# A change to a kernel

A Trainium2 kernel in raw Bass. Each change is traced through the code before it is run; then its result is given, and at the end why.

## The inputs

From the reference program:

~~~python
kernel_name = 'mk_adaln_d1_jaxref_r4_f7cf9a'
~~~

The reference program's inputs, by name, type and shape:

~~~text
L0_attn_x: float32 [4, 1024, 512]
L0_attn_ln1_g: float32 [512]
L0_attn_ln1_b: float32 [512]
L0_attn_ln2_g: float32 [512]
L0_attn_ln2_b: float32 [512]
L0_attn_tm_w: float32 [512]
L0_attn_tm_u: float32 [512]
L0_attn_tm_mu_r: float32 [512]
L0_attn_tm_mu_k: float32 [512]
L0_attn_tm_mu_v: float32 [512]
L0_attn_tm_Wr: float32 [512, 512]
L0_attn_tm_Wk: float32 [512, 512]
L0_attn_tm_Wv: float32 [512, 512]
L0_attn_tm_Wout: float32 [512, 512]
L0_attn_cm_mu_r: float32 [512]
L0_attn_cm_mu_k: float32 [512]
L0_attn_cm_Wr: float32 [512, 512]
L0_attn_cm_Wk: float32 [512, 512]
L0_attn_cm_Wv: float32 [512, 512]
L0_ffn_Wr: float32 [8, 512]
L0_ffn_Wg: float32 [8, 352, 512]
L0_ffn_Wu: float32 [8, 352, 512]
L0_ffn_Wd: float32 [8, 512, 352]
L0_ffn_Wsg: float32 [704, 512]
L0_ffn_Wsu: float32 [704, 512]
L0_ffn_Wsd: float32 [512, 704]
L0_c: float32 [4, 512]
L0_wmod: float32 [512, 3072]
~~~

## The kernel

This version passes the check below. Parts that the changes do not touch are left out, as marked.

~~~python
import math
from contextlib import ExitStack
import concourse.bass as bass
from concourse import mybir
ALU = mybir.AluOpType
ACT = mybir.ActivationFunctionType
AX = mybir.AxisListType
F32 = mybir.dt.float32
F32R = mybir.dt.float32r
I32 = mybir.dt.int32
P = 128
D = 512
C = D // P
B, T = 4, 1024
N = B * T
NT = N // P
TPB = T // P
EPS = 1e-5
E = 8
F = 352
FK = -(-F // P)
# ... lines 22 to 29 left out
SPLIT = 19
LAG = 4
# ... lines 32 to 40 left out
LN_1E8 = 18.420680743952367
# ... lines 42 to 46 left out
        self.sem = sem
        self.at = {name: i + 1 for i, name in enumerate(names)}
# ... lines 49 to 56 left out
    def __init__(self, pair, offset, count, first=0):
        self.pair, self.offset, self.count, self.first = pair, offset, count, first
# ... lines 59 to 67 left out
    def only(self, n):
        return self.pair is None and self.n == n
# ... lines 70 to 77 left out
ROUTED0 = 2 * SPLIT
# ... lines 79 to 150 left out
class Shelf:
    def __init__(self, nc, at):
        self.nc, self.at = nc, at
    def put(self, name, shape, dt=F32):
# ... lines 155 to 162 stand in the diff
    with eng.Fori(0, (high - low) // 2) as k:
        for j in range(2):
            body(Tile(k, low + j, NT))
    for t in range(high, JOIN):
        body(Tile(None, t, NT))
# ... lines 168 to 189 left out
def in_turn(*stages):
    def body(t):
        for stage_of, lag in stages:
            s = t.back(lag)
            if s.real():
                stage_of(s)
    lags = [lag for _, lag in stages]
    return max(0, -min(lags)), max(0, max(lags)), body
# ... lines 198 to 207 left out
        for stage_of, lag in stages:
# ... lines 209 to 212 left out
def build(nc, io, out):
    x_d = io["x"].rearrange("b t d -> (b t) d")
    out_d = out.rearrange("b t d -> (b t) d")
    def scratch(name, shape, dt=F32):
        return nc.dram_tensor(name, shape, dt).ap()
    mod_d = scratch("mod_rows", [B, 6 * D])
# ... lines 219 to 221 left out
    h3_d = scratch("h3_rows", [N, D])
# ... lines 223 to 226 left out
    with ctx:
        def sem(name):
            return ctx.enter_context(nc.semaphore(name))
# ... lines 230 to 233 left out
        def flat(ap):
            return ap.rearrange("p a b -> p (a b)")
        psum = [ctx.enter_context(nc.psum_tensor(f"bank{i}", [P, D], F32)) for i in range(8)]
# ... lines 237 to 254 left out
        vecs = consts.put("vecs", [P, 9, C])
# ... lines 256 to 259 left out
        G1, B1, G2, B2, MUR, MUK, MUV, MUR2, MUK2 = range(9)
        logits = consts.put("logits", [P, NT, 8])
        wrt = consts.put("wrt", [P, C, 8])
        wrt_hl = consts.put("wrt_hl", [P, C, 16], F32R)
        wrt_hi, wrt_lo = wrt_hl[:, :, 0:8], wrt_hl[:, :, 8:16]
# ... lines 265 to 280 stand in the diff
        mod1 = first.put("mod1", [P, B, 2, D])
        h_t = first.put("h_t", [P, 2, D])
        hh = first.put("hh", [P, 2, D])
# ... lines 284 to 290 stand in the diff
        z_t = stage[1][:, 0:D]
        sk_t = stage[1][:, D:2 * D]
        vk_t = stage[1][:, 2 * D:3 * D]
        rw_t = stage[1][:, 3 * D:4 * D]
# ... lines 295 to 300 stand in the diff
        zero_rows = first.put("zero_rows", [P, D])
# ... lines 302 to 305 left out
        mv1h = first.put("mv1h", [P, 2, 2])
# ... lines 307 to 315 stand in the diff
        for i in range(2):
            gu_hi.append(second.put(f"gu{i}_hi", [P, C, GU], F32R))
            gu_in.append(Shelf(nc, second.at).put(f"gu{i}_in", [P, C, GU]))
            gu_lo.append(second.put(f"gu{i}_lo", [P, C, GU], F32R))
# ... lines 320 to 332 left out
        second.at = max(second.at, w1_at + 8 * 4 * C * D + 4 * (2 * D + D + 8 * D))
# ... lines 334 to 345 left out
        sc_rows = second.put("sc_rows", [P, 2, D])
# ... lines 347 to 390 left out
        base = fourth.put("base", [P, NT, D])
# ... lines 392 to 402 left out
        steps_below = temp.put("steps_below", [P, NJ, E])
# ... lines 404 to 411 stand in the diff
        cb_out = raw[1][:, 0:4 * D].rearrange(by_pair, s=2, a=2)
        vec_in = sem("vec_in")
# ... lines 414 to 420 stand in the diff
        gb_in = sem("gb_in")
        x_in = pair_of_sems("x_in")
# ... lines 423 to 443 left out
        sc_out = pair_of_sems("sc_out")
        sc_last_in = pair_of_sems("sc_last_in")
        sc_last_out = sem("sc_last_out")
# ... lines 447 to 453 left out
        const_pool = sem("const_pool")
# ... lines 455 to 460 stand in the diff
        wsplit_lo = sem("wsplit_lo")
        lnx_vec = steps("lnx_vec", "stats", "moments")
        lnx_pool = steps("lnx_pool", "var", "rstd")
        lnh_vec = steps("lnh_vec", "scaled", "h", "stats", "moments")
# ... lines 465 to 512 left out
        route_vec = sem("route_vec")
# ... lines 514 to 530 left out
        SHARED_SPLITS = [("gu", 0), ("dn", 0), ("gu", 1), ("dn", 1)]
        SHARED_HI_STEP, SHARED_LO_STEP = [0, 2, 3, 4], [0, 3, 4, 5]
        def shared_split(part, i):
            return sh_split_lo, SHARED_SPLITS.index((part, i)) + 1
        def shared_halves(part, i):
            if part == "gu":
                return flat(gu_in[i][:]), flat(gu_hi[i][:]), flat(gu_lo[i][:])
# ... lines 538 to 546 stand in the diff
                pe.matmul(acc, act_hi[i], w_hi[i], start=(i == 0), stop=False)
                pe.matmul(acc, act_hi[i], w_lo[i], start=False, stop=False)
                last = pe.matmul(acc, act_lo[i], w_hi[i], start=False, stop=(i == chunks - 1))
            return last
        def chunks_of(ap, n=C):
            return [ap[:, c, :] for c in range(n)]
        def turn(pe, bank, rows):
            for c in range(C):
                last = pe.transpose(bank[:, c * P:(c + 1) * P], rows[:, c * P:(c + 1) * P], ident[:])
# ... lines 556 to 566 left out
        PS_LG = psum[3][:, F:F + 16]
        PS_RANK = psum[3][:, F + 16:F + 16 + (GT + 1) * E].rearrange("p (t e) -> p t e", e=E)
        def mod_t_ready(t):
            batch = t.n // TPB
            return mod_t_in[batch % 2], 16 * (batch // 2) + 16
# ... lines 572 to 580 stand in the diff
        PAD_ROWS_AT = len(GROUPS) * ROUTE_OPS + 3
        SHIFTS_AT = PAD_ROWS_AT + 35
# ... lines 583 to 593 left out
        def wait_a2(eng):
            eng.wait_ge(*lg_vec.done(NT - 1, "copied"))
            for p in range(2):
                eng.wait_ge(xres_out[p], 16 * (NT // 2))
                eng.wait_ge(h3_out[p], 16 * (NT // 2))
        def wait_routed(eng):
            for p in range(2):
                eng.wait_ge(ys_out[p], 16 * len(range(p, NU, 2)))
        PS_X, PS_G, PS_U, PS_H, PS_RT, PS_Y = psum[0], psum[1:3], psum[3:5], psum[5], psum[6], psum[7]
# ... lines 603 to 649 stand in the diff
                row = sp.snap(t.n * P) if t.pair is not None else t.n * P
                if t.back(2).real():
                    sp.wait_ge(*lnh_vec.done(t.back(2).n, "scaled"))
                sp.dma_start(x_t[:, t.p, :], x_d[bass.ds(row, P), :]).then_inc(x_in[t.p], 16)
# ... lines 654 to 662 left out
            def load_hin(t):
# ... lines 664 to 678 left out
            def first_x2(t):
# ... lines 680 to 683 left out
            def load_shared_gu(i):
                sp.dma_start(flat(gu_in[i][:]), io["sh_gu"][i]).then_inc(sw_in[i], 16)
            def shared_gate_up(t):
                if t.only(NT) or t.only(NT + 1):
# ... lines 688 to 694 stand in the diff
                sp.dma_start(dn_in[i][:, 0:whole, :],
                             io["sh_dn"][i][0:whole * P, :].rearrange("(k p) d -> p k d", p=P)).then_inc(sw_in[2 + i], 16)
                sp.dma_start(dn_in[i][0:F - whole * P, whole, :],
                             io["sh_dn"][i][whole * P:F, :]).then_inc(sw_in[2 + i], 16)
            def load_gb(batch):
                sp.dma_start(gb_t[:], mod_d[batch, 5 * D:6 * D].partition_broadcast(P)).then_inc(gb_in, 16)
# ... lines 701 to 752 left out
                sp.wait_ge(*base_vec.done(tile, "base"))
                sp.dma_start(xres_d[row:row + P, :], rs_t[:]).then_inc(rs_out, 16)
            def load_scattered(n):
                if n == 0:
                    sp.wait_ge(route_ones, 2)
                    sp.wait_ge(route_const, 4)
                if n >= 2:
                    sp.wait_ge(sc_out[n % 2], 32 * (n // 2))
                sp.wait_ge(h3_out[n % 2], 16 * (n // 2) + 16)
                sp.dma_start(sc_rows[:, n % 2, :], h3_d[n * P:(n + 1) * P, :]).then_inc(sc_in[n % 2], 16)
# ... lines 763 to 765 left out
            lead, _, channel_step = in_turn((load_mod, 0), (load_x2r, 0), (load_xr, 0), (load_shared, 0), (load_rs, LAG),
# ... lines 767 to 773 left out
            def time_step_and_gate_up(t):
                time_step(t)
# ... lines 776 to 782 stand in the diff
            for b in EARLY_BATCHES:
# ... lines 784 to 790 left out
            def load_gu(j):
                if j >= 2:
                    sp.wait_ge(*rw_lo_vec.done(j - 2, "gu_lo"))
                if j >= NJ:
                    load_raw_gu(sp, j % 2, io["sh_gu"][j - NJ])
                    return
                column = table_column(j)
                expert_of[j] = sp.value_load(eid[0:1, column:column + 1], min_val=0, max_val=E - 1)
                load_raw_gu(sp, j % 2, io["ex_gu"][bass.ds(expert_of[j], 1)].rearrange("a p c -> (a p) c"))
            def load_dn(j):
                if j >= 2:
                    sp.wait_ge(*rw_lo_vec.done(j - 2, "dn_lo"))
                if j >= NJ:
                    load_raw_dn(sp, j % 2, io["sh_dn"][j - NJ])
                else:
                    load_raw_dn(sp, j % 2, io["ex_dn"][bass.ds(expert_of[j], 1)].rearrange("a f d -> (a f) d"))
            def pad_rows(e):
                if e >= 2:
                    sp.wait_ge(pad_out[e % 2], 16 * (e // 2))
# ... lines 810 to 818 stand in the diff
            sp.wait_ge(*base_vec.done(FU - 1, "base"))
            sp.dma_start(xres_d[(FU - 1) * P:FU * P, :], rs_t[:]).then_inc(rs_out, 16)
            sp.wait_ge(pads_zero, 1)
# ... lines 822 to 841 stand in the diff
                first = sp.value_load(row_of_tile[0:1, column:column + 1], min_val=0,
                                      max_val=XS_ROWS - (P if is_single(j) else R))
                if k >= 2:
                    sp.wait_ge(*x_pe.done(k - 2, "turned"))
                sp.dma_start(ex_x[:, k % 2, :], xs_d[bass.ds(first + half * P, P), :]).then_inc(ex_in[k % 2], 16)
# ... lines 847 to 856 stand in the diff
                    sp.wait_ge(fb_in[n % 2], 16 * (n // 2))
                sp.dma_start(base[:, n, :], xres_d[n * P:(n + 1) * P, :]).then_inc(fb_in[n % 2], 16)
# ... lines 859 to 879 left out
            for n in range(2 * COMBINED_FIRST, NT):
                sp.wait_ge(*base_vec.done(n, "base"))
                sp.dma_start(out_d[n * P:(n + 1) * P, :], base[:, n, :]).then_inc(tail_out, 16)
# ... lines 883 to 886 left out
        def _(pool):
# ... lines 888 to 893 stand in the diff
            pool.memset(h1T[:, 1, :, P:P + 1], 0.0).then_inc(const_ready, 1)
            pool.wait_ge(const_pool, 2)
            pool.affine_select(out=ident[:], in_=ident[:], compare_op=ALU.not_equal, fill=1.0, base=0,
                               pattern=[[-1, P]], channel_multiplier=1).then_inc(const_ready, 1)
            pool.tensor_scalar(keep[:], keep_i[:], 0.0, None, ALU.is_gt).then_inc(const_ready, 1)
# ... lines 899 to 941 left out
            def scatter(n):
                pool.wait_ge(route_vec, (group_of(n) + 1) * ROUTE_OPS)
                pool.wait_ge(sc_in[n % 2], 16 * (n // 2) + 16)
                for k in range(2):
                    pool.indirect_dma_start(xs_d, bass.IndirectOffsetOnAxis(ap=slots[:, k, n:n + 1], axis=0),
                                            sc_rows[:, n % 2, :], None).then_inc(sc_out[n % 2], 16)
# ... lines 948 to 990 left out
            pool.iota(first_row_i[:, NPAIR:NJ, :], [[P, NSINGLE], [0, E]], base=0,
                      channel_multiplier=0).then_inc(table_const_i, 1)
            pool.wait_ge(table_const_i, 2)
# ... lines 994 to 1006 stand in the diff
            wait_routed(pool)
            for pair in range(NT // 2):
                for k, (rows, arrived) in enumerate(((cb_y1, y1_in), (cb_y2, y2_in))):
                    if pair >= 2:
                        pool.wait_ge(*(cb_vec.done(pair - 2, "both") if k else cb_act.done(pair - 2, "first")))
                    for a in range(2):
                        n = 2 * pair + a
                        pool.indirect_dma_start(rows[:, pair % 2, a, :], None, ys_d,
                                                bass.IndirectOffsetOnAxis(ap=out_slots[:, k, n:n + 1], axis=0)
# ... lines 1016 to 1030 stand in the diff
                    act.wait_ge(*mix_vec.done(t.back(1).n, "first_col"))
                for c in range(C):
                    last = act.activation(h1T[:, t.p, c, 1:P + 1], PS_T1[:, c * P:(c + 1) * P], ACT.Identity,
                                          bias=vecs[:, B1, c:c + 1], scale=vecs[:, G1, c:c + 1])
                last.then_inc(h1T_act.sem, 1)
            def mix_hi(t):
# ... lines 1037 to 1041 left out
            def sr(t):
# ... lines 1043 to 1046 left out
            def sk(t):
# ... lines 1048 to 1059 stand in the diff
                    act.wait_ge(*mix2_vec.done(t.back(1).n, "first_col"))
                for c in range(C):
                    last = act.activation(h2T[:, t.p, c, 1:P + 1], PS_T23[:, c * P:(c + 1) * P], ACT.Identity,
                                          bias=vecs[:, B2, c:c + 1], scale=vecs[:, G2, c:c + 1])
                last.then_inc(h2T_act.sem, 1)
# ... lines 1065 to 1176 left out
            def routed_x_hi(k):
                if k >= 2:
                    act.wait_ge(*u_pe.done(ROUTED0 + k - 2, "up"))
                else:
                    act.wait_ge(*u_pe.done(max(u for u in UNIT if UNIT[u].early and UNIT[u].x_slot == k), "up"))
                act.wait_ge(*x_pe.done(k, "turned"))
                act.activation(flat(ex_x_hi[k % 2]), PS_X[:], ACT.Copy).then_inc(x_act.sem, 1)
# ... lines 1184 to 1197 left out
                act.dma_start(ys_d[first:first + P, :], y_rows[:, k % 2, :]).then_inc(ys_out[k % 2], 16)
# ... lines 1199 to 1212 stand in the diff
                unit = UNIT[u]
# ... lines 1214 to 1226 left out
            def first_product(q):
# ... lines 1228 to 1236 left out
                for a in range(2):
                    n = 2 * q + a
                    last = act.activation(cb_out[:, p, a, :], cb_y1[:, p, a, :], ACT.Copy, scale=w1[:, n, :])
# ... lines 1240 to 1253 left out
                    store_y(NU - 2 + unit.half)
# ... lines 1255 to 1308 stand in the diff
            def x_moments(t):
                bridge(dve, 0, lnx_vec.done(t.n, "stats"))
# ... lines 1311 to 1316 stand in the diff
                                         ALU.mult).then_inc(lnh_vec.sem, 1)
            def h_of(t):
# ... lines 1319 to 1326 stand in the diff
                                         mod1[:, bass.ds(batch, 1), 0, :].rearrange("p a d -> p (a d)"), ALU.mult,
                                         ALU.add).then_inc(lnh_vec.sem, 1)
            def h_stats(t):
                dve.wait_ge(*lnh_vec.done(t.n, "h"))
                dve.bn_stats(st1h[:, t.p, :], h_t[:, t.p, :]).then_inc(lnh_vec.sem, 1)
            def h_moments(t):
                bridge(dve, 1, lnh_vec.done(t.n, "stats"))
                dve.bn_aggr(mv1h[:, t.p, :], st1h[:, t.p, :]).then_inc(lnh_vec.sem, 1)
            def hhat(t):
# ... lines 1336 to 1340 left out
            def first_col(t):
# ... lines 1342 to 1345 left out
            def mixes(t):
# ... lines 1347 to 1349 left out
                for m, mu in enumerate((MUR, MUK, MUV)):
                    for c in range(C):
                        last = dve.scalar_tensor_tensor(mix1[:, m, c, :], diff1[:, c, :], vecs[:, mu, c:c + 1],
                                                        h1T[:, t.p, c, 0:P], ALU.mult, ALU.add)
                last.then_inc(mix_vec.sem, 1)
            def mix_lo(t):
# ... lines 1356 to 1359 left out
            def z_of(t):
# ... lines 1361 to 1363 left out
                dve.tensor_tensor(z_t, PS_K[:], u_bc[:], ALU.add).then_inc(post_vec.sem, 1)
            def vk_of(t):
                dve.wait_ge(*rkv_pe.done(t.n, "v"))
                if t.back(1).real():
                    dve.wait_ge(*rw_pool.done(t.back(1).n, "rw"))
# ... lines 1369 to 1374 stand in the diff
            def x2_of(t):
# ... lines 1376 to 1386 stand in the diff
            def moments_2(t):
# ... lines 1388 to 1500 left out
                    dve.wait_ge(*base_vec.done(tile - 1, "base"))
# ... lines 1502 to 1699 left out
            def x_lo(k):
                dve.wait_ge(*x_act.done(k, "hi"))
                dve.tensor_tensor(flat(ex_x_lo[k % 2]), PS_X[:], flat(ex_x_hi[k % 2]).bitcast(F32),
                                  ALU.subtract).then_inc(x_vec.sem, 1)
# ... lines 1704 to 1709 left out
            def y_of_unit(k):
                if k >= 2:
                    dve.wait_ge(ys_out[k % 2], 16 * (k // 2))
                dve.wait_ge(*u_pe.done(ROUTED0 + k, "down"))
                dve.tensor_copy(y_rows[:, k % 2, :], PS_Y[:]).then_inc(y_row_vec.sem, 1)
# ... lines 1715 to 1722 stand in the diff
                hid_of(u)
                pieces(BEHIND_HID, u)
                if not unit.half:
                    if unit.n == FU:
# ... lines 1727 to 1732 stand in the diff
                if unit.k + 1 < NU:
                    x_lo(unit.k + 1)
# ... lines 1735 to 1744 left out
            def weighted(q):
# ... lines 1746 to 1748 left out
                for a in range(2):
                    last = dve.scalar_tensor_tensor(cb_out[:, p, a, :], cb_y2[:, p, a, :], w2[:, 2 * q + a, :],
# ... lines 1751 to 1792 left out
            hidlo_rows(UNITS - 1)
# ... lines 1794 to 1809 stand in the diff
                pe.wait_ge(*hh_vec.done(t.n, "hhat"))
                turn(pe, PS_T1, hh[:, t.p, :]).then_inc(t1_pe.sem, 1)
            def mixed_product(t, m, w, bank):
                return product(pe, bank[:], chunks_of(xm_hi[:, t.p, m]), chunks_of(xm_lo[:, t.p, m]),
                               chunks_of(hi[w]), chunks_of(lo[w]))
# ... lines 1815 to 1831 stand in the diff
                    pe.wait_ge(*rw_vec.done(t.back(1).n, "rw_lo"))
                pe.wait_ge(*rw_pool.done(t.n, "rw"))
                turn(pe, PS_TR, rw_t).then_inc(rw_pe.sem, 1)
# ... lines 1835 to 1844 stand in the diff
                    pe.wait_ge(*h2T_act.done(t.back(1).n, "h2T"))
# ... lines 1846 to 1852 left out
            def r2(t):
                if t.back(1).real():
# ... lines 1855 to 1860 stand in the diff
            def k2(t):
# ... lines 1862 to 1866 left out
                        chunks_of(lo["k2"])).then_inc(rk2_pe.sem, 1)
# ... lines 1868 to 1879 left out
                        chunks_of(lo["v2"])).then_inc(tk_pe.sem, 1)
# ... lines 1881 to 2033 left out
            def turn_rows(k):
                if k:
                    pe.wait_ge(*x_vec.done(k - 1, "lo"))
                pe.wait_ge(ex_in[k % 2], 16 * (k // 2) + 16)
                turn(pe, PS_X, ex_x[:, k % 2, :]).then_inc(x_pe.sem, 1)
# ... lines 2039 to 2048 stand in the diff
                if u == EARLY0 + 1:
# ... lines 2050 to 2077 left out
    io = {name: nc.dram_tensor("in_" + name, v.shape, mybir.dt.from_np(v.dtype), kind="ExternalInput").ap()
          for name, v in arrays.items()}
# ... lines 2080 to 2083 left out
~~~

## The check

Each version is built for the chip and then run in the instruction-level simulator with its race detector on. The run must end, and the outputs must be finite and agree with the reference within bounds. A version can fail by a data race, a semaphore race, a deadlock, NaN or inf, wrong values, a read of memory that it has not written, or a refusal by the build. The simulator fills memory that was never written with NaN and refuses most reads of bytes that still belong to an earlier tile.

## Change 1, to the kernel above

~~~diff
--- before.py
+++ after.py
@@ -155,8 +155,8 @@
         tensor = self.nc.alloc_sbuf_tensor_at(name, shape, dt, offset=self.at)
         self.at += -(-4 * math.prod(shape[1:]) // 32) * 32
         return tensor
-def time_mix(eng, lead, lag, body):
-    low = lag + 2 + lag % 2
+def time_mix(eng, lead, lag, body, low=None):
+    low = low or lag + 2 + lag % 2
     high = min(NT - lead, JOIN) // 2 * 2
     for t in range(-lead, low):
         body(Tile(None, t, NT))
@@ -265,16 +265,20 @@
         bridge_col = consts.put("bridge_col", [P, 4])
         W1 = ["r", "k", "v", "o"]
         W2 = ["r2", "k2", "v2"]
-        hi, lo = {}, {}
+        hi, lo, weight_in = {}, {}, {}
         w2_at = consts.at
         wmod = Shelf(nc, w2_at).put("wmod", [P, C, 6 * D])
         w2_shelf = Shelf(nc, w2_at)
         for w in W2:
-            hi[w], lo[w] = w2_shelf.put(f"w_{w}_hi", [P, C, D], F32R), w2_shelf.put(f"w_{w}_lo", [P, C, D], F32R)
+            hi[w] = w2_shelf.put(f"w_{w}_hi", [P, C, D], F32R)
+            weight_in[w] = Shelf(nc, w2_shelf.at).put(f"w_{w}_in", [P, C, D])
+            lo[w] = w2_shelf.put(f"w_{w}_lo", [P, C, D], F32R)
         w1_at = w2_shelf.at
         w1_shelf = Shelf(nc, w1_at)
         for w in W1:
-            hi[w], lo[w] = w1_shelf.put(f"w_{w}_hi", [P, C, D], F32R), w1_shelf.put(f"w_{w}_lo", [P, C, D], F32R)
+            hi[w] = w1_shelf.put(f"w_{w}_hi", [P, C, D], F32R)
+            weight_in[w] = Shelf(nc, w1_shelf.at).put(f"w_{w}_in", [P, C, D])
+            lo[w] = w1_shelf.put(f"w_{w}_lo", [P, C, D], F32R)
         first = w1_shelf
         x_t = first.put("x_t", [P, 2, D])
         xh = first.put("xh", [P, D])
@@ -284,7 +288,6 @@
         diff1 = first.put("diff1", [P, C, P])
         h1T = first.put("h1T", [P, 2, C, P + 1])
         xm_hi = first.put("xm_hi", [P, 2, 3, C, P], F32R)
-        last_stage = Shelf(nc, first.at).put("last_stage", [P, C * D])
         xm_lo = first.put("xm_lo", [P, 2, 3, C, P], F32R)
         stage = [first.put(f"stage{i}", [P, C * D]) for i in range(2)]
         mix1 = stage[0][:, 0:3 * D].rearrange("p (m c t) -> p m c t", m=3, c=C)
@@ -295,6 +298,8 @@
         sr_more = first.put("sr_more", [P, D])
         sr_t = [stage[0][:, 3 * D:4 * D], sr_more[:]]
         u_bc = first.put("u_bc", [P, D])
+        mod_home = Shelf(nc, first.at)
+        sa_rows, ca_rows = mod_home.put("sa_rows", [P, D]), mod_home.put("ca_rows", [P, D])
         rw_hi = first.put("rw_hi", [P, C, P], F32R)
         rw_lo = first.put("rw_lo", [P, C, P], F32R)
         hin_t = first.put("hin_t", [P, 2, D])
@@ -307,9 +312,13 @@
         rstd1h = first.put("rstd1h", [P, 2, 1])
         var1 = first.put("var1", [P, 2])
         cT = first.put("cT", [P, C, B])
+        ga_rows = first.put("ga_rows", [P, D])
         assert first.at <= nc.sbuf_usable_end
-        mod_rows = [ring[0:B, p, :] for ring in (h_t, hh, hin_t) for p in range(2)]
-        gate_sign, gate_neg = xh[0:B, :], flat(diff1[0:B, :, :])
+        ones_row = sr_more[0:1, 0:P]
+        SA, CA, GA, SB, CB, GB = range(6)
+        mod_rows = {SA: sa_rows[0:B, :], CA: ca_rows[0:B, :], GA: ga_rows[0:B, :], SB: hin_t[0:B, 0, :],
+                    CB: hin_t[0:B, 1, :], GB: ga_rows[0:B, :]}
+        gate_size = xh[0:B, :]
         second = Shelf(nc, w1_at)
         gu_hi, gu_lo, dn_hi, dn_lo = [], [], [], []
         gu_in, dn_in = [], []
@@ -404,8 +413,9 @@
         eid_f = temp.put("eid_f", [P, NJ, 1])
         row_f = temp.put("row_f", [P, NJ, 1])
         assert temp.at <= w2_at + 4 * (2 * RAW - D)
+        LAST_HOME = {24: 7, 25: 8, 26: 0, 27: 1, 28: 2, 29: 3, 30: 5, 31: 6}
         def last_rows(n):
-            return base[:, n - 26, :] if n < 30 else sc_rows[:, n % 2, :]
+            return base[:, LAST_HOME[n], :]
         by_pair = "p (s a d) -> p s a d"
         cb_y1 = raw[0][:, 0:4 * D].rearrange(by_pair, s=2, a=2)
         cb_y2 = raw[0][:, 4 * D:8 * D].rearrange(by_pair, s=2, a=2)
@@ -414,7 +424,7 @@
         c_in = sem("c_in")
         wmod_in = [sem(f"wmod_in{q}") for q in range(3)]
         u_in = sem("u_in")
-        w_in = [sem(f"w_in{i}") for i in range(3)]
+        w_in = [sem(f"w_in{i}") for i in range(len(W1))]
         mod_out = sem("mod_out")
         mod1_in = sem("mod1_in")
         mod_t_in = pair_of_sems("mod_t_in")
@@ -455,6 +465,7 @@
         const_ready = sem("const_ready")
         silu_c = sem("silu_c")
         mod_mm = sem("mod_mm")
+        mod_act = sem("mod_act")
         mod_vec = sem("mod_vec")
         u_ready = sem("u_ready")
         wsplit_hi = sem("wsplit_hi")
@@ -538,9 +549,10 @@
             return flat(dn_in[i][:]), flat(dn_hi[i][:]), flat(dn_lo[i][:])
         ORDER = W1 + W2
         NW = len(ORDER)
-        staged = [stage[i % 2][:] for i in range(NW - 1)]
-        staged.append(last_stage[:])
-        staged_in = [(w_in[i % 2], 16 * (i // 2) + 16) for i in range(NW - 1)] + [(w_in[2], 16)]
+        def weight_arrived(w):
+            return w_in[ORDER.index(w) % len(W1)], 16 * (ORDER.index(w) // len(W1)) + 16
+        def split_at(w):
+            return ORDER.index(w) + 1
         def product(pe, acc, act_hi, act_lo, w_hi, w_lo):
             chunks = len(act_hi)
             for i in range(chunks):
@@ -572,9 +584,16 @@
         def wait_h_rows(eng):
             for p in range(2):
                 eng.wait_ge(h_out[p], 16 * (NT // 2))
-        MOD_AT = [1, 2, 7, 8, 9, 14]
-        MOD_DONE = MOD_AT[-1]
-        CONSTS = 5
+        GATE_OPS = 4
+        MOD_BANK = {SA: psum[0], CA: psum[1], GA: psum[3], SB: psum[4], CB: psum[5], GB: psum[7]}
+        MOD_TURN = {SA: 1, CA: 2, GA: 5, SB: 6, CB: 7, GB: 8}
+        SPREAD_TURN = {SA: 3, CA: 4}
+        MOD_COPIED = {SA: 1, CA: 2, SB: 5, CB: 6}
+        SPREAD = psum[6:8]
+        SPLIT_IN_STEP = {-4: ["r", "k"], -2: ["v"], 0: ["o"], 5: ["r2"], 8: ["k2"], 11: ["v2"]}
+        GATE_IN_STEP = {1: GA, 3: GB}
+        SPLITS_DONE = 12
+        CONSTS = 6
         ROUTE_OPS = 25
         ROUTE_LESS_MAX, ROUTE_HOT, ROUTE_RANK = 2, 17, 19
         EARLY_BATCHES = range(FU // TPB, (SPLIT - 1) // TPB + 1)
@@ -603,47 +622,50 @@
         block = ctx.enter_context(nc.Block())
         @block.sync
         def _(sp):
-            names = ["ln1_g", "ln1_b", "ln2_g", "ln2_b", "mu_r", "mu_k", "mu_v", "mu_r2", "mu_k2"]
             def load_wmod(q):
                 for c in range(C):
                     sp.dma_start(wmod[:, c, 2 * q * D:2 * (q + 1) * D],
                                  io["wmod"][c * P:(c + 1) * P, 2 * q * D:2 * (q + 1) * D]).then_inc(wmod_in[q], 16)
-            def load_weight(i):
-                if 2 <= i < NW - 1:
-                    sp.wait_ge(wsplit_lo, i - 1)
-                sp.dma_start(staged[i].rearrange("p (c n) -> p c n", c=C),
-                             io["w_" + ORDER[i]].rearrange("(c p) n -> p c n", p=P)).then_inc(staged_in[i][0], 16)
-            def store_mod(m):
-                sp.wait_ge(mod_vec, MOD_AT[m])
-                sp.dma_start(mod_d[:, m * D:(m + 1) * D], mod_rows[m]).then_inc(mod_out, 16)
+            def load_weight(w):
+                sp.dma_start(weight_in[w][:], io["w_" + w].rearrange("(c p) n -> p c n", p=P)).then_inc(w_in[ORDER.index(w) % len(W1)], 16)
+            def store_mod(m, stored):
+                sp.dma_start(mod_d[:, m * D:(m + 1) * D], mod_rows[m]).then_inc(stored, 16)
             sp.dma_start(cT[:], io["cT"].rearrange("(c p) b -> p c b", p=P)).then_inc(c_in, 16)
+            sp.dma_start(x_t[:, 0, :], x_d[0:P, :]).then_inc(x_in[0], 16)
             load_wmod(0)
-            load_weight(0)
-            load_weight(1)
+            load_weight("r")
+            load_weight("k")
+            sp.dma_start(x_t[:, 1, :], x_d[P:2 * P, :]).then_inc(x_in[1], 16)
             load_wmod(1)
+            load_weight("v")
             load_wmod(2)
-            for t in range(2):
-                sp.dma_start(x_t[:, t, :], x_d[t * P:(t + 1) * P, :]).then_inc(x_in[t], 16)
-            store_mod(0)
-            store_mod(1)
-            for i in range(2, len(W1)):
-                load_weight(i)
-            sp.wait_ge(mod_out, 32)
-            for b in range(B):
-                sp.dma_start(flat(mod1[:, b]), mod_d[b, 0:2 * D].partition_broadcast(P)).then_inc(mod1_in, 16)
-            for m in range(2, 6):
-                store_mod(m)
-            for i in range(len(W1), NW - 1):
-                load_weight(i)
+            load_weight("o")
+            sp.dma_start(u_bc[:], io["u"].partition_broadcast(P)).then_inc(u_in, 16)
+            for m in (SA, CA):
+                sp.wait_ge(mod_act, MOD_COPIED[m])
+                store_mod(m, mod_out)
             sp.wait_ge(*lnh_vec.done(0, "scaled"))
             sp.dma_start(x_t[:, 0, :], x_d[2 * P:3 * P, :]).then_inc(x_in[0], 16)
-            sp.dma_start(u_bc[:], io["u"].partition_broadcast(P)).then_inc(u_in, 16)
-            sp.dma_start(wrt[:], io["wrT"].rearrange("(c p) e -> p c e", p=P)).then_inc(vec_in, 16)
-            for i, name in enumerate(names):
-                sp.dma_start(vecs[:, i, :], io[name].rearrange("(c p) -> p c", p=P),
-                             allow_slow_non_contiguous=True).then_inc(vec_in, 16)
-            load_weight(NW - 1)
-            sp.wait_ge(mod_out, 96)
+            sp.wait_ge(mod_out, 32)
+            for b in range(1, B):
+                sp.dma_start(flat(mod1[:, b]), mod_d[b, 0:2 * D].partition_broadcast(P)).then_inc(mod1_in, 16)
+            def later_mod(t):
+                if t.only(0):
+                    sp.wait_ge(mod_act, MOD_COPIED[CB])
+                    store_mod(SB, mod_out)
+                    store_mod(CB, mod_out)
+                    sp.wait_ge(mod_mm, MOD_TURN[GB])
+                    for w in W2:
+                        load_weight(w)
+                if t.only(2):
+                    sp.wait_ge(mod_out, 64)
+                    sp.wait_ge(mod_vec, GATE_OPS)
+                    store_mod(GA, mod_out)
+                if t.only(4):
+                    sp.wait_ge(mod_vec, 2 * GATE_OPS)
+                    store_mod(GB, mod_out)
+                if t.only(5):
+                    sp.wait_ge(mod_out, 96)
             def load_x(t):
                 if t.pair is None and t.n < 3:
                     return
@@ -688,7 +710,7 @@
                     sp.wait_ge(*rkv_pe.done(NT - 1, "v"))
                     load_shared_gu(t.n - NT)
             time_lead, time_lag, time_step = in_turn((store_x2, 3), (load_x, -5), (store_h, -3), (spare_rows, 0),
-                                                     (load_hin, 2), (first_x2, 0))
+                                                     (later_mod, 0), (load_hin, 2), (first_x2, 0))
             time_mix(sp, time_lead, time_lag, time_step)
             def load_shared_dn(i):
                 whole = FK - 1
@@ -776,7 +798,7 @@
                 shared_gate_up(t)
             joined(lead, time_lag, time_step_and_gate_up, channel_step_and_rows)
             def load_last_scattered(n):
-                sp.dma_start(last_rows(n), h3_d[n * P:(n + 1) * P, :]).then_inc(sc_last_in[n // 30], 16)
+                sp.dma_start(last_rows(n), h3_d[n * P:(n + 1) * P, :]).then_inc(sc_last_in[int(n >= 28)], 16)
             sp.wait_ge(*tk_pe.done(NT - 1, "cv"))
             def load_mod3(b, arrived):
                 sp.dma_start(mod3[:, b, :], mod_d[b, 5 * D:6 * D].partition_broadcast(P)).then_inc(arrived, 16)
@@ -810,9 +832,7 @@
                 first = sp.value_load(pad_row[0:1, e:e + 1], min_val=e * REGION, max_val=e * REGION + N)
                 sp.dma_start(xs_d[bass.ds(first, P), :], y_rows[:, 0, :]).then_inc(pad_out[e % 2], 16)
             wait_a2(sp)
-            for n in range(24, 26):
-                load_scattered(n)
-            for n in range(26, 30):
+            for n in range(24, NT):
                 load_last_scattered(n)
             for n in range(FU, FU + 2):
                 load_residual(n)
@@ -822,20 +842,14 @@
             sp.wait_ge(route_vec, PAD_ROWS_AT)
             for e in range(E // 2):
                 pad_rows(e)
-            for n in range(30, NT):
-                sp.wait_ge(sc_out[n % 2], 32 * 13)
-                load_last_scattered(n)
-            for e in range(E // 2, E):
-                pad_rows(e)
             sp.wait_ge(raw_pad, 2)
             sp.wait_ge(route_done, 1)
             load_gu(0)
             load_dn(0)
+            for e in range(E // 2, E):
+                pad_rows(e)
             for n in range(FU + 2, SPLIT):
                 load_residual(n)
-            sp.wait_ge(route_vec, SHIFTS_AT)
-            load_gu(1)
-            load_dn(1)
             def load_rows(k):
                 j, half = UNIT[ROUTED0 + k].load, UNIT[ROUTED0 + k].half
                 column = table_column(j)
@@ -847,10 +861,14 @@
             sp.wait_ge(h3T_out, 16 * NT)
             for p in range(2):
                 sp.wait_ge(pad_out[p], 16 * (E // 2))
-                sp.wait_ge(sc_out[p], 32 * 13)
-            sp.wait_ge(sc_last_out, 32 * (NT - 26))
-            for k in range(3):
+                sp.wait_ge(sc_out[p], 32 * 12)
+            sp.wait_ge(sc_last_out, 32 * (NT - 24))
+            for k in range(2):
                 load_rows(k)
+            sp.wait_ge(route_vec, SHIFTS_AT)
+            load_gu(1)
+            load_dn(1)
+            load_rows(2)
             sp.wait_ge(rs_out, 16 * FU)
             def load_base(n):
                 if n >= 2:
@@ -888,6 +906,7 @@
             pool.memset(ident[:], 0.0).then_inc(const_pool, 1)
             pool.iota(keep_i[:].rearrange("p (t c) -> p t c", c=C), [[0, NT // TPB], [1, TPB], [0, C]], base=0,
                       channel_multiplier=0).then_inc(const_pool, 1)
+            pool.memset(sr_more[:, 0:P], 1.0).then_inc(const_ready, 1)
             pool.memset(zero_rows[:], 0.0).then_inc(zeroed, 1)
             pool.memset(eps[:], EPS).then_inc(const_ready, 1)
             pool.memset(minus_half[:], -0.5).then_inc(const_ready, 1)
@@ -994,13 +1013,11 @@
             pool.tensor_copy(first_row[:], first_row_i[:]).then_inc(table_const, 1)
             def scatter_last(n):
                 pool.wait_ge(route_vec, (group_of(n) + 1) * ROUTE_OPS)
-                pool.wait_ge(sc_last_in[n // 30], 64 if n < 30 else 32)
+                pool.wait_ge(sc_last_in[int(n >= 28)], 64)
                 for k in range(2):
                     pool.indirect_dma_start(xs_d, bass.IndirectOffsetOnAxis(ap=slots[:, k, n:n + 1], axis=0),
                                             last_rows(n), None).then_inc(sc_last_out, 16)
-            for n in range(24, 26):
-                scatter(n)
-            for n in range(26, NT):
+            for n in range(24, NT):
                 scatter_last(n)
             pool.wait_ge(*rw_lo_vec.done(NJ, "dn_lo"))
             pool.wait_ge(slots_done, 1)
@@ -1016,15 +1033,48 @@
                                                 ).then_inc(arrived[pair % 2], 16)
         @block.scalar
         def _(act):
+            names = ["ln1_g", "ln1_b", "ln2_g", "ln2_b", "mu_r", "mu_k", "mu_v", "mu_r2", "mu_k2"]
+            def load_vector(i):
+                act.dma_start(vecs[:, i, :], io[names[i]].rearrange("(c p) -> p c", p=P),
+                              allow_slow_non_contiguous=True).then_inc(vec_in, 16)
+            def split_hi(w):
+                act.wait_ge(*weight_arrived(w))
+                act.activation(flat(hi[w][:]), flat(weight_in[w][:]), ACT.Copy).then_inc(wsplit_hi, 1)
+            def mod_row(m):
+                act.wait_ge(mod_mm, MOD_TURN[m])
+                act.activation(mod_rows[m], MOD_BANK[m][0:B, :], ACT.Copy,
+                               bias=1.0 if m in (CA, CB) else 0.0).then_inc(mod_act, 1)
+            def first_batch(m):
+                act.wait_ge(mod_mm, SPREAD_TURN[m])
+                act.activation(mod1[:, 0, m, :], SPREAD[m][:], ACT.Copy).then_inc(mod_act, 1)
             act.wait_ge(c_in, 16)
             act.activation(cT[:], cT[:], ACT.Silu).then_inc(silu_c, 1)
-            for i, w in enumerate(ORDER):
-                act.wait_ge(*staged_in[i])
-                if w == W2[0]:
-                    act.wait_ge(mod_mm, 6)
-                act.activation(flat(hi[w][:]), staged[i], ACT.Copy).then_inc(wsplit_hi, 1)
-            act.wait_ge(vec_in, 160)
-            act.activation(wrt_hi, wrt[:], ACT.Copy).then_inc(wsplit_hi, 1)
+            for i in (G1, B1, MUR, MUK, MUV):
+                load_vector(i)
+            split_hi("r")
+            mod_row(SA)
+            split_hi("k")
+            mod_row(CA)
+            for m in (SA, CA):
+                first_batch(m)
+            act.wait_ge(vec_in, 80)
+            for i in (G2, B2, MUR2, MUK2):
+                load_vector(i)
+            act.dma_start(wrt[:], io["wrT"].rearrange("(c p) e -> p c e", p=P)).then_inc(vec_in, 16)
+            def opening(t):
+                if t.only(-2):
+                    split_hi("v")
+                if t.only(-1):
+                    mod_row(SB)
+                    mod_row(CB)
+                    split_hi("o")
+                for step, weights in SPLIT_IN_STEP.items():
+                    if step > 0 and t.only(step - 1):
+                        for w in weights:
+                            split_hi(w)
+                if t.only(SPLITS_DONE - 2):
+                    act.wait_ge(vec_in, 160)
+                    act.activation(wrt_hi, wrt[:], ACT.Copy).then_inc(wsplit_hi, 1)
             def h1T_of(t):
                 act.wait_ge(*t1_pe.done(t.n, "turned"))
                 if t.back(1).real():
@@ -1048,12 +1098,17 @@
                 act.wait_ge(*post_vec.done(t.n, "z"))
                 act.activation(sk_t, z_t, ACT.Sigmoid).then_inc(sk_act.sem, 1)
             def rwhi(t):
+                if t.only(0):
+                    act.wait_ge(mod_out, 32)
                 if t.back(1).real():
                     act.wait_ge(*rw_pe.done(t.back(1).n, "out"))
                 act.wait_ge(*rw_pe.done(t.n, "turned"))
                 act.activation(flat(rw_hi[:]), PS_TR[:], ACT.Copy).then_inc(rw_act.sem, 1)
-            time_lead, time_lag, time_step = in_turn((sk, 1), (sr, 0), (rwhi, 2), (mix_hi, -1), (h1T_of, -2))
-            time_mix(act, time_lead, time_lag, time_step)
+            time_lead, time_lag, stages_of = in_turn((sk, 1), (sr, 0), (rwhi, 2), (mix_hi, -1), (h1T_of, -2))
+            def time_step(t):
+                stages_of(t)
+                opening(t)
+            time_mix(act, time_lead, time_lag, time_step, SPLITS_DONE)
             def h2T_of(t):
                 act.wait_ge(*t2_pe.done(t.n, "turned"))
                 if t.back(1).real():
@@ -1199,14 +1254,13 @@
             for u in range(EARLY0, ROUTED0):
                 unit = UNIT[u]
                 hidhi(u - 1)
-                if u == ROUTED0 - 1:
-                    routed_x_hi(0)
                 for piece in HI_FIRST[u]:
                     expert_hi(*piece)
                 silu(u, unit.slot)
                 if unit.half and unit.n + 2 < SPLIT:
                     act.wait_ge(*u_pe.done(u, "up"))
                     load_turned(unit.n + 2)
+            routed_x_hi(0)
             act.wait_ge(h3T_out, 16 * NT)
             expert_hi(0, "dn")
             for u in range(ROUTED0, LATE0):
@@ -1255,54 +1309,40 @@
             hidhi(UNITS - 1)
         @block.vector
         def _(dve):
-            def split_lo(i):
-                w = ORDER[i]
-                dve.wait_ge(wsplit_hi, i + 1)
-                dve.tensor_tensor(flat(lo[w][:]), staged[i], flat(hi[w][:]).bitcast(F32),
+            def split_lo(w):
+                dve.wait_ge(wsplit_hi, split_at(w))
+                dve.tensor_tensor(flat(lo[w][:]), flat(weight_in[w][:]), flat(hi[w][:]).bitcast(F32),
                                   ALU.subtract).then_inc(wsplit_lo, 1)
-            def mod_row(m):
-                dve.wait_ge(mod_mm, m + 1)
-                step = MOD_AT[m - 1] if m else 0
-                if m in (GA, GB):
-                    dve.wait_ge(mod_vec, step)
-                    dve.tensor_scalar(gate_sign, psum[m][0:B, :], 0.0, 2.0, ALU.is_ge, ALU.mult).then_inc(mod_vec, 1)
-                    dve.tensor_scalar(gate_neg, psum[m][0:B, :], -1.0, 0.25, ALU.mult, ALU.max).then_inc(mod_vec, 1)
-                    dve.wait_ge(mod_vec, step + 2)
-                    dve.tensor_scalar(gate_sign, gate_sign, -1.0, None, ALU.add).then_inc(mod_vec, 1)
-                    dve.tensor_tensor(gate_neg, psum[m][0:B, :], gate_neg, ALU.max).then_inc(mod_vec, 1)
-                    dve.wait_ge(mod_vec, step + 4)
-                    dve.tensor_tensor(mod_rows[m], gate_sign, gate_neg, ALU.mult).then_inc(mod_vec, 1)
-                else:
-                    dve.tensor_scalar(mod_rows[m], psum[m][0:B, :], 1.0 if m in (CA, CB) else 0.0, None,
-                                      ALU.add).then_inc(mod_vec, 1)
-            SA, CA, GA, SB, CB, GB = range(6)
-            split_lo(0)
-            split_lo(1)
-            mod_row(SA)
-            mod_row(CA)
-            mod_row(GA)
-            split_lo(2)
-            mod_row(SB)
-            mod_row(CB)
-            mod_row(GB)
-            split_lo(3)
+            def gate_row(m):
+                bank, rows = MOD_BANK[m][0:B, :], mod_rows[m]
+                step = GATE_OPS * (m == GB)
+                dve.wait_ge(mod_mm, MOD_TURN[m])
+                if m == GB:
+                    dve.wait_ge(mod_out, 80)
+                    dve.wait_ge(mod_vec, GATE_OPS)
+                dve.tensor_scalar(rows, bank, 0.0, 2.0, ALU.is_ge, ALU.mult).then_inc(mod_vec, 1)
+                dve.tensor_scalar(gate_size, bank, -1.0, 0.25, ALU.mult, ALU.max).then_inc(mod_vec, 1)
+                dve.wait_ge(mod_vec, step + 2)
+                dve.tensor_tensor(gate_size, bank, gate_size, ALU.max).then_inc(mod_vec, 1)
+                dve.wait_ge(mod_vec, step + 3)
+                dve.scalar_tensor_tensor(rows, rows, -1.0, gate_size, ALU.add, ALU.mult).then_inc(mod_vec, 1)
+                dve.wait_ge(mod_vec, step + 4)
             dve.wait_ge(const_ready, CONSTS)
-            dve.wait_ge(mod_vec, MOD_DONE)
-            dve.wait_ge(mod1_in, 16 * B)
-            def split_staged(t):
-                if t.pair is None and t.n == 0:
-                    for i in range(len(W1), NW - 1):
-                        split_lo(i)
-                    dve.wait_ge(wsplit_lo, NW - 1)
-            def split_last(t):
-                if t.pair is None and t.n == 0:
-                    split_lo(NW - 1)
+            def opening(t):
+                if t.pair is not None:
+                    return
+                for w in SPLIT_IN_STEP.get(t.offset, ()):
+                    split_lo(w)
+                if t.offset in GATE_IN_STEP:
+                    gate_row(GATE_IN_STEP[t.offset])
+                if t.only(-1):
+                    dve.wait_ge(u_in, 16)
+                    dve.tensor_scalar(u_bc[:], u_bc[:], LN_1E8, None, ALU.add).then_inc(u_ready, 1)
+                if t.only(0):
+                    dve.wait_ge(u_ready, 1)
+                if t.only(SPLITS_DONE - 1):
                     dve.wait_ge(wsplit_hi, NW + 1)
                     dve.tensor_tensor(wrt_lo, wrt[:], wrt_hi.bitcast(F32), ALU.subtract).then_inc(wsplit_lo, 1)
-                    dve.wait_ge(u_in, 16)
-                    dve.wait_ge(wsplit_lo, NW + 1)
-                    dve.tensor_scalar(u_bc[:], u_bc[:], LN_1E8, None, ALU.add).then_inc(u_ready, 1)
-                    dve.wait_ge(u_ready, 1)
             def x_stats(t):
                 dve.wait_ge(x_in[t.p], 16 * t.half + 16)
                 dve.bn_stats(st1[:, t.p, :], x_t[:, t.p, :]).then_inc(lnx_vec.sem, 1)
@@ -1311,6 +1351,10 @@
                 dve.bn_aggr(mv1[:, t.p, :], st1[:, t.p, :]).then_inc(lnx_vec.sem, 1)
             def scaled(t):
                 batch = t.n // TPB
+                if t.only(0):
+                    dve.wait_ge(mod_act, SPREAD_TURN[CA])
+                elif t.only(TPB):
+                    dve.wait_ge(mod1_in, 16 * (B - 1))
                 dve.wait_ge(*lnx_vec.done(t.n, "moments"))
                 dve.scalar_tensor_tensor(xh[:], x_t[:, t.p, :], mv1[:, t.p, 0:1],
                                          mod1[:, bass.ds(batch, 1), 1, :].rearrange("p a d -> p (a d)"), ALU.subtract,
@@ -1319,8 +1363,6 @@
                 batch = t.n // TPB
                 if t.back(2).real():
                     dve.wait_ge(h_out[t.p], 16 * t.half)
-                elif t.n == 0:
-                    dve.wait_ge(mod_out, 96)
                 dve.wait_ge(*lnx_pool.done(t.n, "rstd"))
                 dve.wait_ge(*lnh_vec.done(t.n, "scaled"))
                 dve.scalar_tensor_tensor(h_t[:, t.p, :], xh[:], rstd1[:, t.p, :],
@@ -1369,6 +1411,8 @@
                 dve.wait_ge(*sk_act.done(t.n, "sk"))
                 dve.tensor_tensor(vk_t, PS_V[t.p][:], sk_t, ALU.mult).then_inc(post_vec.sem, 1)
             def rwlo(t):
+                if t.only(0):
+                    dve.wait_ge(mod_out, 32)
                 dve.wait_ge(*rw_act.done(t.n, "rw_hi"))
                 dve.tensor_tensor(flat(rw_lo[:]), PS_TR[:], flat(rw_hi[:]).bitcast(F32),
                                   ALU.subtract).then_inc(rw_vec.sem, 1)
@@ -1376,11 +1420,20 @@
                 dve.wait_ge(*rw_pe.done(t.n, "out"))
                 dve.wait_ge(hin_in[t.p], 16 * t.half + 16)
                 dve.tensor_tensor(hin_t[:, t.p, :], PS_O[:], hin_t[:, t.p, :], ALU.add).then_inc(x2_vec.sem, 1)
-            time_lead, time_lag, time_step = in_turn(
+            time_lead, time_lag, later_stages = in_turn(
                 (first_col, -1), (z_of, 1), (x2_of, 3), (x_stats, -4), (scaled, -3), (hhat, -2), (h_of, -3),
-                (x_moments, -4), (split_last, -1), (mixes, -1), (h_stats, -3), (vk_of, 1), (rwlo, 2), (h_moments, -3),
-                (split_staged, -3), (mix_lo, -1))
-            time_mix(dve, time_lead, time_lag, time_step)
+                (x_moments, -4), (mixes, -1), (h_stats, -3), (vk_of, 1), (rwlo, 2), (h_moments, -3),
+                (mix_lo, -1))
+            _, _, first_stages = in_turn(
+                (first_col, -1), (hhat, -2), (scaled, -3), (h_of, -3), (h_stats, -3), (h_moments, -3),
+                (x_stats, -4), (x_moments, -4), (mixes, -1), (mix_lo, -1))
+            def time_step(t):
+                if t.pair is None and t.offset < 0:
+                    first_stages(t)
+                else:
+                    later_stages(t)
+                opening(t)
+            time_mix(dve, time_lead, time_lag, time_step, SPLITS_DONE)
             def stats_2(t):
                 dve.wait_ge(x2_in[t.p], 16 * t.half + 16)
                 dve.bn_stats(st2[:, t.p, :], x2_t[:, t.p, :]).then_inc(ln2_vec.sem, 1)
@@ -1715,8 +1768,6 @@
             for u in range(EARLY0, ROUTED0):
                 unit = UNIT[u]
                 hidlo_rows(u - 1)
-                if u == ROUTED0 - 1:
-                    x_lo(0)
                 pieces(BEFORE_HID, u)
                 for piece in LO_BEFORE[u]:
                     expert_lo(*piece)
@@ -1727,6 +1778,7 @@
                         base_fused(FU - 1, 2 * FU - 1, True)
                     else:
                         base_of(unit.n - 1)
+            x_lo(0)
             expert_lo(0, "dn")
             for u in range(ROUTED0, LATE0):
                 unit = UNIT[u]
@@ -1794,16 +1846,27 @@
             base_of(NT - 1)
         @block.tensor
         def _(pe):
-            pe.wait_ge(silu_c, 1)
-            for m in range(6):
-                if m % 2 == 0:
-                    pe.wait_ge(wmod_in[m // 2], 16 * C)
+            def mod_product(m):
+                pe.wait_ge(wmod_in[m // 2], 16 * C)
                 for c in range(C):
-                    last = pe.matmul(psum[m][0:B, :], cT[:, c, :], wmod[:, c, m * D:(m + 1) * D], start=(c == 0),
+                    last = pe.matmul(MOD_BANK[m][0:B, :], cT[:, c, :], wmod[:, c, m * D:(m + 1) * D], start=(c == 0),
                                      stop=(c == C - 1))
                 last.then_inc(mod_mm, 1)
+            pe.wait_ge(silu_c, 1)
             pe.wait_ge(const_ready, CONSTS)
-            pe.wait_ge(mod_vec, MOD_DONE)
+            for m in (SA, CA):
+                mod_product(m)
+            for m in (SA, CA):
+                pe.wait_ge(mod_act, MOD_COPIED[m])
+                pe.matmul(SPREAD[m][:], ones_row, mod_rows[m][0:1, :], start=True, stop=True).then_inc(mod_mm, 1)
+            mod_product(GA)
+            def opening(t):
+                if t.only(-2):
+                    mod_product(SB)
+                if t.only(-1):
+                    mod_product(CB)
+                    pe.wait_ge(mod_act, SPREAD_TURN[CA])
+                    mod_product(GB)
             def t1(t):
                 if t.back(1).real():
                     pe.wait_ge(*h1T_act.done(t.back(1).n, "h1T"))
@@ -1815,17 +1878,22 @@
             def r(t):
                 if t.back(1).real():
                     pe.wait_ge(*sr_act.done(t.back(1).n, "sr"))
-                if t.pair is None and t.n == 0:
-                    pe.wait_ge(wsplit_lo, NW + 1)
+                if t.only(0):
+                    pe.wait_ge(wsplit_lo, split_at("r"))
                 pe.wait_ge(*mix_vec.done(t.n, "mix_lo"))
                 mixed_product(t, 0, "r", PS_R).then_inc(rkv_pe.sem, 1)
             def k(t):
                 if t.back(1).real():
                     pe.wait_ge(*post_vec.done(t.back(1).n, "z"))
+                if t.only(0):
+                    pe.wait_ge(wsplit_lo, split_at("k"))
                 mixed_product(t, 1, "k", PS_K).then_inc(rkv_pe.sem, 1)
             def v(t):
                 if t.back(2).real():
                     pe.wait_ge(*post_vec.done(t.back(2).n, "vk"))
+                if t.only(0):
+                    pe.wait_ge(wsplit_lo, split_at("v"))
+                    pe.wait_ge(mod_act, MOD_COPIED[CB])
                 mixed_product(t, 2, "v", PS_V[t.p]).then_inc(rkv_pe.sem, 1)
             def trw(t):
                 if t.back(1).real():
@@ -1835,10 +1903,16 @@
             def o(t):
                 if t.back(1).real():
                     pe.wait_ge(*x2_vec.done(t.back(1).n, "x2"))
+                if t.only(0):
+                    pe.wait_ge(wsplit_lo, split_at("o"))
+                    pe.wait_ge(mod_vec, GATE_OPS)
                 pe.wait_ge(*rw_vec.done(t.n, "rw_lo"))
                 product(pe, PS_O[:], chunks_of(rw_hi), chunks_of(rw_lo), chunks_of(hi["o"]),
                         chunks_of(lo["o"])).then_inc(rw_pe.sem, 1)
-            time_lead, time_lag, time_step = in_turn((r, 0), (trw, 2), (k, 0), (t1, -2), (v, 0), (o, 2))
+            time_lead, time_lag, stages_of = in_turn((r, 0), (trw, 2), (k, 0), (t1, -2), (v, 0), (o, 2))
+            def time_step(t):
+                stages_of(t)
+                opening(t)
             time_mix(pe, time_lead, time_lag, time_step)
             def t2(t):
                 if t.back(1).real():
@@ -1855,6 +1929,7 @@
                     pe.wait_ge(*post2_act.done(t.back(1).n, "sr2"))
                 else:
                     pe.wait_ge(*sr_act.done(NT - 1, "sr"))
+                    pe.wait_ge(wsplit_lo, NW + 1)
                 pe.wait_ge(*mix2_vec.done(t.n, "mix_lo"))
                 product(pe, PS_R2[:], chunks_of(xm2_hi[:, 0]), chunks_of(xm2_lo[:, 0]), chunks_of(hi["r2"]),
                         chunks_of(lo["r2"])).then_inc(rk2_pe.sem, 1)
@@ -2039,10 +2114,10 @@
             for u in range(EARLY0, UNITS):
                 if ROUTED0 <= u < LATE0 - 1:
                     turn_rows(u + 1 - ROUTED0)
-                elif u == ROUTED0 - 1:
-                    turn_rows(0)
                 turn_hid(u - 1)
                 up(u)
+                if u == ROUTED0 - 1:
+                    turn_rows(0)
                 if u == EARLY0:
                     fused_last_down(u - 1)
                     continue
~~~

### Trace

1. The hunks in order.
- `time_mix` gains `low=None`.
- `weight_in[w]` is placed on the bytes of `lo[w]`; `last_stage` goes.
- `sa_rows`/`ca_rows` are placed under `rw_hi`/`rw_lo`; `ga_rows` is new. `mod_rows` is a dict, with SB/CB in `hin_t`; `ones_row` is in `sr_more`, `gate_size` in `xh`.
- `last_rows` maps n=24..31 to `base` slots 7,8,0,1,2,3,5,6.
- `w_in` becomes four semaphores; `mod_act` is new.
- New tables give MOD banks 0,1,3,4,5,7, SPREAD banks 6,7 and the turns; CONSTS is 6.
- sync: new start order, `later_mod`, a new order of last scatters, pads, `load_gu(1)` and `load_rows`.
- gpsimd: one memset more, `scatter_last` for eight tiles.
- scalar: vector loads, splits, mod copies, `opening`; `routed_x_hi(0)` moves behind the loop.
- vector: `gate_row`, `opening`, `first_stages`; `x_lo(0)` moves.
- tensor: products spread over steps, two K=1 matmuls, split waits; `turn_rows(0)` follows `up`.

2. Do the `mod_mm` counts fit? The tensor order is SA 1, CA 2, spreads 3 and 4, GA 5, SB 6 (step -2), CB 7 and GB 8 (step -1). MOD_TURN and SPREAD_TURN agree. `mod_act` counts SA 1, CA 2, two `first_batch` copies 3 and 4, SB 5, CB 6, as in MOD_COPIED. The wait `mod_act >= SPREAD_TURN[CA]` is 4, the second copy. These close.

3. `const_ready`: the `sr_more`, `eps`, `minus_half` and `h1T` memsets, `affine_select` and `keep` make 6. `ones_row` is written before the tensor wait on 6. Scalar rewrites `sr_more` at `sr(1)`, after it has waited on `mod_mm` 4, so the spread reads are over. The spread takes lhsT [1,128] and rhs [1,512] and fills one bank with 128 copies of batch 0's row, which is what `mod1[:, 0, m, :]` needs. `bias=1.0` on CA/CB replaces the old add; it is an immediate, and the Trainium skill (ScalarE: Activation LUTs) allows immediate bias.

4. `w_in`: r, k, v, o take indices 0..3 at 16; r2, k2, v2 take 0..2 at 32. Can a second load meet the first wait? They are issued after `mod_act` 6 and `mod_mm` 8. Scalar increments to 6 at step -1, after `split_hi("v")` at -2 and r, k before it. The first waits are passed, so this closes. `mod_mm` 8 also ends every read of `wmod`, whose 6*512*4*4 = 49152 bytes equal the W2 shelf's 3*2*8192.

5. Split counts: `wsplit_hi` is r1 k2 v3 o4, r2 at scalar step 4, k2 at 7, v2 at 10, `wrt` 8th at 10. Vector splits at -4, -2, 0, 5, 8, 11 and `wrt_lo` at 11. The low bound 12 keeps these steps unrolled on both engines. The in-place subtract has identical element positions. Tensor waits 1..4 before r, k, v, o of tile 0 and NW+1 = 8 before the first `r2`.

6. `mod_out`: SA and CA reach 32, and sync waits for 32 before it issues more. At step 0 SB and CB are stored (64); step 2 waits 64, then stores GA (80); step 4 stores GB (96); step 5 waits 96. Sync has lag 3, so low is 3+2+1 = 6 and step 5 is unrolled. `load_hin(0)` runs at step 2 behind `later_mod`, so `hin_t` is free. `rwhi(0)` and `rwlo(0)` wait 32 before they overwrite `sa_rows`/`ca_rows`. No wait can be met early by a mixture, since each later store follows sync's wait on the earlier ones.

7. `gate_row`: rows = 2 or 0; size = max(-x, 0.25), then max with x; (rows-1)*size. Four increments, with waits at 2, 3 and 4, give the former values. GB waits `mod_out` 80 before it reuses `ga_rows`. `xh` is free because `h_stats` waited on "h" of the same step, and the last gate wait ends before the next `scaled`.

8. Is there a cycle at GB? Vector step 3 needs sync step 2. That step needs `scaled(5)` and `h(5)` (vector step 2), `mod_vec` 4 (vector step 1), and `mod_act` 6 and `mod_mm` 8 (step -1). Scalar at -1 needs tensor CB at -1, behind `t1(1)`, which needs `hhat(1)` at vector -1. Vector -1 needs `mix_hi(0)`, which comes before `mod_row(SB)` on scalar. Vector at -2 places `hhat(0)` before `split_lo("v")`, so scalar's `h1T_of(0)` can run first. No cycle.

9. Vector data: `vec_in` 80 covers G1, B1, MUR, MUK, MUV, and the next five loads are issued after that wait. Vector gets the order through `h1T_act`. `mod1` batches 1..3 are awaited at `scaled(8)`, vector step 5, unrolled, with 48. Tile 0 waits `mod_act` 4. `x_t[:,0]` is reloaded only after `scaled(0)`. `u_bc` is adjusted at -1, awaited at 0, first read at step 1.

10. Banks: is any mod bank overwritten early? The PS_ names of this phase are left out. The waits in `v(0)` (`mod_act` 6) and `o(0)` (`mod_vec` 4) fit V on 5/6 and O on 3; banks 0 and 1 are released by `mod_act` 2, bank 7 by `mod_act` 4 before GB. Bank 7 is read at vector step 3 and would be wrong only if an early stage used it; that line is not printed. The phase names seven banks (T1, R, K, V twice, TR, O), so one is spare.

11. Space: `first` grows by 2048 bytes. Printed: 65536 (W1) + 49152 (W2) + 94240 (printed large tiles of `first`, with `ga_rows`) = 208928. Against about 212,800 bytes (about 208 KiB), about 3,900 bytes remain for constants and small tiles. Printed constants give 160+1024+128+256+32 = 1600, `ident` 512, and `keep`/`keep_i`, if plain tiles, 1024: about 3136, plus several hundred for small tiles. That is very tight, and the total cannot be formed exactly. A real risk of the assert remains.

12. Last scatters: tiles 24..27 give `sc_last_in[0]` 64, 28..31 give `[1]` 64. `sc_last_out` is 8*32; `sc_out` is 12 tiles * 32 per parity. `load_base` follows the wait on `sc_last_out`. What else lies under `base` 5..8 is left out; slot 4 is skipped, which indicates a neighbour was considered.

13. `load_rows(0)` and `(1)` now precede the wait on SHIFTS_AT. Is `row_of_tile` written by then? They follow `route_done`, after which `load_gu(0)` already reads `eid`; the producer lines are left out. The temporaries end below 2*RAW-D floats, so SHIFTS_AT plausibly guards `raw[1]` only, and `load_gu(1)` keeps that wait.

14. Routed start: tensor does `up(37)`, then `turn_rows(0)`; scalar and vector take tile 0 after their loops. `turn_rows(1)` at u=38 waits `x_lo(0)`, which needs only work of units up to 37 whose products are issued earlier. `load_residual(18)` waits at most for base of tile 17, formed at unit 36, before `turn_rows(0)`. `load_rows(2)` waits for `turn_rows(0)`, already fed. No cycle. `pad_out` is awaited before `load_rows`, so `y_rows` reuse stays ordered.

15. No printed line produces a fault. The leading risks are the SBUF assert of step 11, then unseen aliases of `base` 5..8 and the producer of `row_of_tile`. The riskiest new access is the aliasing of `sa_rows` with `rw_hi`, closed by `act.wait_ge(mod_out, 32)`. The forecast is a pass.

Verdict before the run: it passes the check (chance of passing: 73 in 100).

### Result

The version passed the check. It also gave the right result on a Trainium2 chip.

## Why change 1 passed

A near version failed with a semaphore race:

~~~text
SemaphoreRace: The program ends on core 0 but no engine of the core is ordered after these semaphore increments. Wait for each on core 0 before the program ends (a plain Pool drain also waits for Pool's own DMAs):
  semaphore $110 mod_out: SP (I-307) (incremented it to 96)
~~~

From that version to this one:

~~~diff
--- before.py
+++ after.py
@@ -665,5 +665,5 @@
                     sp.wait_ge(mod_vec, 2 * GATE_OPS)
                     store_mod(GB, mod_out)
-                if t.only(6):
+                if t.only(5):
                     sp.wait_ge(mod_out, 96)
             def load_x(t):
~~~

The easiest place to break is the end of `mod_out`. Sync's largest lag is `(store_x2, 3)`, so `low = low or lag + 2 + lag % 2` gives 3 + 2 + 1 = 6. The unrolled opening covers `range(-lead, low)`, whose last step is 5. From there tiles carry a pair, and `only` demands `self.pair is None`.

So `if t.only(5): sp.wait_ge(mod_out, 96)` is emitted, one step after `store_mod(GB, mod_out)`. With `only(6)` the opening never reaches 6, the loop's tiles fail the pair test, and the wait is never emitted. The near version's message says this: no engine is ordered after SP's increment of `mod_out` to 96. The largest other printed wait is vector's 80.

The deciding rule is the message's: some engine of the core must be ordered after each DMA's semaphore increment before the program ends. The code decides whether the wait exists. That wait also protects data: `load_gb` reads the GB columns of `mod_d`. The Trainium skill's DMA page orders a DMA's read after an earlier DMA's write by the completion semaphore; the message does not name that read. The near version on a chip: not run.

The trace in hindsight. Step 6 decided it: "low is 3+2+1 = 6 and step 5 is unrolled".

One sentence there is false: "each later store follows sync's wait on the earlier ones". GB's store has no sync wait on 80. It follows sync's wait on `mod_vec` 8, which vector reaches only after `dve.wait_ge(mod_out, 80)`. The conclusion stands.

Step 11's sum recounts to 208928, leaving about 3,900 bytes; the build settles that it fits. Steps 10, 12, 13 and 14 rested partly on left-out lines or guesses: the bank names, what lies under `base`, "plausibly guards `raw[1]` only", and the waits in `load_residual`. The result settles these for the checked build and inputs.

To carry over. When a wait is tied to one step of a partly unrolled pipeline, compute that engine's unrolled range from its own lags and check that the step lies inside it, and that the last DMA increment still has a waiter.
